# A change to a kernel

A Trainium2 kernel in raw Bass for eight cores. Each change is traced through the code before it is run; then its result is given, and at the end why.

## The reference

~~~python
import numpy as np
import jax
import jax.numpy as jnp
def _softmax(x, axis=-1):
    return jax.nn.softmax(x, axis=axis)
def _gelu(x):
    return jax.nn.gelu(x, approximate=True)
def _silu(x):
    return jax.nn.silu(x)
def _sigmoid(x):
    return jax.nn.sigmoid(x)
def _layernorm(x, axis=-1, eps=1e-5):
    m = jnp.mean(x, axis=axis, keepdims=True)
    v = jnp.var(x, axis=axis, keepdims=True)
    return (x - m) / jnp.sqrt(v + eps)
def _scatter_add(tgt, idx, src, axis=0):
    return tgt.at[idx].add(src)
def _segment_sum(src, seg, n):
    return jax.ops.segment_sum(src, seg, n)
kernel_name = 'mk_conv_preact_d2_conv_nhwc384_e50372'
def setup_inputs(seed: int = 0):
    np.random.seed(seed)
    _w = jnp.asarray
    def _rec_inputs():
        import jax
        import jax.numpy as jnp
        _gk = jax.random.key(seed)
        x = -0.000357 + 1 * jax.random.normal(jax.random.fold_in(_gk, 1), (16, 56, 56, 384), jnp.float32)
        return x
    x = _rec_inputs()
    def _L0_conv_setup():
        import jax, jax.numpy as jnp
        import numpy as np
        SHIFT_SIZE = 5
        PAD = SHIFT_SIZE // 2
        def _shift_list(pad, C):
            base = list(range(-pad, pad + 1)) + list(range(pad - 1, -pad, -1))
            n = C // len(base) + 1
            return (base * n)[:C]
        def cycle_shift_vertical(x, pad):
            B, C, H, W = x.shape
            shifts = jnp.array(_shift_list(pad, C))
            padded = jnp.pad(x, ((0, 0), (0, 0), (pad, pad), (0, 0)))
            row_idx = pad + jnp.arange(H)[None, :] - shifts[:, None]
            return jnp.take_along_axis(padded, row_idx[None, :, :, None], axis=2)
        key = jax.random.key(seed)
        ks = jax.random.split(key, 11)
        B, H, W, C = (16, 56, 56, 384)
        Cq = C // 4
        s = lambda k, shp, fan: jax.random.normal(k, shp, jnp.float32) * (1.0 / np.sqrt(fan))
        return {'x': jax.random.normal(ks[0], (B, H, W, C), jnp.float32), 'w_h': s(ks[1], (C, C), C), 'b_h': jnp.zeros((C,), jnp.float32), 'w_c': s(ks[2], (C, C), C), 'b_c': jnp.zeros((C,), jnp.float32), 'w_r1': s(ks[3], (C, Cq), C), 'b_r1': jnp.zeros((Cq,), jnp.float32), 'w_r2': s(ks[4], (Cq, 3 * C), Cq), 'b_r2': jnp.zeros((3 * C,), jnp.float32), 'w_p': s(ks[5], (C, C), C), 'b_p': jnp.zeros((C,), jnp.float32)}
    _L0_conv_all = _L0_conv_setup()
    _L0_conv_in = {k: v for k, v in _L0_conv_all.items() if k in ('w_h', 'b_h', 'w_c', 'b_c', 'w_r1', 'b_r1', 'w_r2', 'b_r2', 'w_p', 'b_p', )}
    del _L0_conv_all
    def _L1_conv_setup():
        import jax, jax.numpy as jnp
        import numpy as np
        WINDOW = (1, 5, 20)
        FILL = 1.0
        def box_sum(x, axis, w):
            if w == 1:
                return x
            lo = w // 2
            hi = w - lo - 1
            xm = jnp.moveaxis(x, axis, -1)
            shp = xm.shape
            xr = xm.reshape(-1, 1, shp[-1])
            k = jnp.ones((1, 1, w), x.dtype)
            y = jax.lax.conv_general_dilated(xr, k, window_strides=(1,), padding=[(lo, hi)])
            return jnp.moveaxis(y.reshape(shp), -1, axis)
        key = jax.random.key(seed)
        x = jax.random.normal(key, (2, 256, 256, 384), dtype=jnp.float32)
        return {'x': x}
    _L1_conv_all = _L1_conv_setup()
    _L1_conv_in = {k: v for k, v in _L1_conv_all.items() if k in ()}
    del _L1_conv_all
    return {
        "x": x,
        "L0_conv_w_h": _L0_conv_in["w_h"],
        "L0_conv_b_h": _L0_conv_in["b_h"],
        "L0_conv_w_c": _L0_conv_in["w_c"],
        "L0_conv_b_c": _L0_conv_in["b_c"],
        "L0_conv_w_r1": _L0_conv_in["w_r1"],
        "L0_conv_b_r1": _L0_conv_in["b_r1"],
        "L0_conv_w_r2": _L0_conv_in["w_r2"],
        "L0_conv_b_r2": _L0_conv_in["b_r2"],
        "L0_conv_w_p": _L0_conv_in["w_p"],
        "L0_conv_b_p": _L0_conv_in["b_p"],
    }
def reference(x, L0_conv_w_h, L0_conv_b_h, L0_conv_w_c, L0_conv_b_c, L0_conv_w_r1, L0_conv_b_r1, L0_conv_w_r2, L0_conv_b_r2, L0_conv_w_p, L0_conv_b_p):
    import jax
    import jax.numpy as jnp
    def _L0_conv_ref(x, w_h, b_h, w_c, b_c, w_r1, b_r1, w_r2, b_r2, w_p, b_p):
        import jax, jax.numpy as jnp
        import numpy as np
        SHIFT_SIZE = 5
        PAD = SHIFT_SIZE // 2
        def _shift_list(pad, C):
            base = list(range(-pad, pad + 1)) + list(range(pad - 1, -pad, -1))
            n = C // len(base) + 1
            return (base * n)[:C]
        def cycle_shift_vertical(x, pad):
            B, C, H, W = x.shape
            shifts = jnp.array(_shift_list(pad, C))
            padded = jnp.pad(x, ((0, 0), (0, 0), (pad, pad), (0, 0)))
            row_idx = pad + jnp.arange(H)[None, :] - shifts[:, None]
            return jnp.take_along_axis(padded, row_idx[None, :, :, None], axis=2)
        B, H, W, C = x.shape
        xs = cycle_shift_vertical(jnp.transpose(x, (0, 3, 1, 2)), PAD)
        xs = jnp.transpose(xs, (0, 2, 3, 1))
        x_h = xs @ w_h + b_h
        x_w = x_h
        x_c = x @ w_c + b_c
        a = jnp.mean(x_h + x_w + x_c, axis=(1, 2))
        a = jax.nn.gelu(a @ w_r1 + b_r1, approximate=False) @ w_r2 + b_r2
        a = a.reshape(B, C, 3).transpose(2, 0, 1)
        a = jax.nn.softmax(a, axis=0)[:, :, None, None, :]
        out = x_h * a[0] + x_w * a[1] + x_c * a[2]
        return out @ w_p + b_p
    def _L1_conv_ref(x):
        import jax, jax.numpy as jnp
        import numpy as np
        WINDOW = (1, 5, 20)
        FILL = 1.0
        def box_sum(x, axis, w):
            if w == 1:
                return x
            lo = w // 2
            hi = w - lo - 1
            xm = jnp.moveaxis(x, axis, -1)
            shp = xm.shape
            xr = xm.reshape(-1, 1, shp[-1])
            k = jnp.ones((1, 1, w), x.dtype)
            y = jax.lax.conv_general_dilated(xr, k, window_strides=(1,), padding=[(lo, hi)])
            return jnp.moveaxis(y.reshape(shp), -1, axis)
        w0, w1, w2 = WINDOW
        s = box_sum(box_sum(x, 1, w0), 2, w1)
        num = box_sum(s * s, 3, w2)
        d = box_sum(box_sum(box_sum(x * x, 1, w0), 2, w1), 3, w2)
        c0 = box_sum(jnp.ones((x.shape[1],), x.dtype), 0, w0)
        c1 = box_sum(jnp.ones((x.shape[2],), x.dtype), 0, w1)
        norm = c0[:, None] * c1[None, :]
        denum = d * norm[None, :, :, None]
        return jnp.nan_to_num(num / denum, nan=FILL)
    def _gn(v, G=32, eps=1e-5):
        B_, H_, W_, C_ = v.shape
        g = v.reshape(B_, H_, W_, G, C_ // G)
        m = jnp.mean(g, axis=(1, 2, 4), keepdims=True)
        s = jnp.var(g, axis=(1, 2, 4), keepdims=True)
        return ((g - m) / jnp.sqrt(s + eps)).reshape(v.shape)
    def _ln_c(v, eps=1e-6):
        m = jnp.mean(v, axis=-1, keepdims=True)
        s = jnp.var(v, axis=-1, keepdims=True)
        return (v - m) / jnp.sqrt(s + eps)
    def _ln_t(v, eps=1e-5):
        m = jnp.mean(v, axis=-1, keepdims=True)
        s = jnp.var(v, axis=-1, keepdims=True)
        return (v - m) / jnp.sqrt(s + eps)
    def _to_tokens(v):
        B_, H_, W_, C_ = v.shape
        return v.reshape(B_, H_ * W_, C_)
    def _from_tokens(t, like):
        return t.reshape(like.shape)
    x = x + _L0_conv_ref(_gn(x), L0_conv_w_h, L0_conv_b_h, L0_conv_w_c, L0_conv_b_c, L0_conv_w_r1, L0_conv_b_r1, L0_conv_w_r2, L0_conv_b_r2, L0_conv_w_p, L0_conv_b_p)
    x = x + _L1_conv_ref(_gn(x))
    return x
_drawn_inputs = setup_inputs
def setup_inputs(seed=0):
    import zlib
    import numpy as np
    out = dict(_drawn_inputs(seed))
    spreads = {'L0_conv_b_h': (0.0, 0.1),
     'L0_conv_b_c': (0.0, 0.1),
     'L0_conv_b_r1': (0.0, 0.523),
     'L0_conv_b_r2': (0.0, 0.1),
     'L0_conv_b_p': (0.0, 0.1)}
    factors = {}
    for name, (base, spread) in spreads.items():
        noise = np.random.default_rng([zlib.crc32(name.encode()), seed]).standard_normal(out[name].shape)
        drawn = base * np.exp(spread * noise) if base else spread * noise
        out[name] = jnp.asarray(drawn.astype(out[name].dtype))
    for name, factor in factors.items():
        out[name] = (out[name] * factor).astype(out[name].dtype)
    return out
~~~

## The kernel

This version passes the check below. Parts that the changes do not touch are left out, as marked.

~~~python
import numpy as np
import concourse.bass as bass
from concourse import mybir
from contextlib import ExitStack
WINDOW_W, WINDOW_C = 5, 20
LOW, HIGH = WINDOW_C // 2, WINDOW_C - WINDOW_C // 2 - 1
SHIFT_PERIOD = 8
SHIFTS = (-2, -1, 0, 1, 2, 1, 0, -1)
MOVED = tuple(r for r in range(SHIFT_PERIOD) if SHIFTS[r])
STILL = tuple(r for r in range(SHIFT_PERIOD) if not SHIFTS[r])
GROUPS = 32
EPS = 1e-5
TINY = 2.0 ** -63
P = 128
CORES = 8
ERF_TOP = (-2.72614225801306e-10, 2.77068142495902e-08, -2.10102402082508e-06, -5.69250639462346e-05,
           -7.34990630326855e-04, -2.95459980854025e-03, -1.60960333262415e-02)
ERF_LOW = (0.0, 0.0, -1.45660718464996e-05, -2.13374055278905e-04, -1.68282697438203e-03,
           -7.37332916720468e-03, -1.42647390514189e-02)
def geometry(shape):
    B, H, W, C = shape
    g = dict(B=B, H=H, W=W, C=C, KT=C // P, NPX=H * W, ROWS=8)
    g["PITCH"] = W + 2
    g["CHUNKS"] = H // g["ROWS"]
    g["CPX"] = g["ROWS"] * W
    return g
def edge_rows(C):
    KT, rows, at = C // P, [], 0
    for k in range(KT - 1):
        rows.append((k, P - LOW, LOW, at))
        at += LOW
    for k in range(1, KT):
        rows.append((k, 0, HIGH, at))
        at += HIGH
    return rows, at
def channel_slabs(C):
    KT, each = C // P, P // SHIFT_PERIOD
    def block(t, r):
        return [t * P + q * SHIFT_PERIOD + r for q in range(each)]
    last = [block(KT - 1, r) for r in MOVED]
    more = SHIFT_PERIOD - len(MOVED)
    slabs = [sum([block(t, r) for r in MOVED] + last[more * t:more * (t + 1)], []) for t in range(KT - 1)]
    rest = sum(last[more * (KT - 1):], [])
    return slabs, rest, [c for c in range(C) if c % SHIFT_PERIOD in STILL]
def constant_blob(g):
    C, KT, W, H = g["C"], g["KT"], g["W"], g["H"]
    blobs, at = ([], []), {}
    def put(name, a, blob=0):
        full = np.zeros((P, a.shape[1]), np.float32)
        full[:a.shape[0]] = a
        n = sum(b.shape[1] for b in blobs[blob])
        blobs[blob].append(full)
        at[name] = (n, n + a.shape[1])
# ... lines 54 to 60 left out
    slabs, rest, _ = channel_slabs(C)
# ... lines 62 to 67 left out
    rows, _ = edge_rows(C)
    for m in range(KT):
        edge = np.zeros((P, P))
# ... lines 71 to 92 left out
    def __init__(self, eng, sem, per_image, image):
        self.eng, self.sem, self.per, self.base, self.k = eng, sem, per_image, per_image * image, 0
    def __call__(self, ins):
        self.k += 1
        ins.then_inc(self.sem, 1)
    def settle(self):
        self.eng.wait_ge(self.sem, self.base + self.k)
    def then(self, ins):
        self(ins)
        self.settle()
    def end(self):
        assert self.k == self.per, (self.k, self.per)
def build(nc, g, at, xP, whT, whsT, wcT, w_p, w_r1, w_r2, vecs, blob, ones, outP):
    f32, f16, bf16 = mybir.dt.float32, mybir.dt.float16, mybir.dt.bfloat16
    ALU, ACT, AX = mybir.AluOpType, mybir.ActivationFunctionType, mybir.AxisListType
    B, H, W, C, KT, NPX = (g[k] for k in ("B", "H", "W", "C", "KT", "NPX"))
    ROWS, CHUNKS, CPX, PITCH = (g[k] for k in ("ROWS", "CHUNKS", "CPX", "PITCH"))
    assert B == 2
    CQ = w_r1.shape[1]
    BANK = 512
    HALO = 2 * W
    SLAB = ROWS * PITCH
    LEAD = WINDOW_W
    ROW = LEAD + SLAB
    WS = 64.0
    GM = KT * CHUNKS
    NF = 2 * KT
    SLOT = (0, 1, 2, 0, 1, 2, 1)
    SLOTS = 3
    USES = [SLOT.count(s) for s in range(SLOTS)]
    slabs, rest, still = channel_slabs(C)
    FULL, REST = len(slabs), len(rest)
    REST_K = 3 * REST
    NH = FULL * P + REST_K
    EACH = P // SHIFT_PERIOD
    STILL_AT, STILL_STEP = STILL[0], STILL[1] - STILL[0]
    XG0, XG1, XH, XA = 14, 15, 12, 10
    READS = ((0, 1, 2, 3, 4, 5, 6), (6, 5, 4, 0, 1, 2, 3))
    STAGED = (4, 5, 6)
    EDGES, EDGE_N = edge_rows(C)
    LOWROW = P // 2
    EDGE_K = LOWROW + EDGE_N
    x_v = xP.rearrange("b n p (t q) -> b n p t q", t=KT)
    out_v = outP.rearrange("b n p (t q) -> b n p t q", t=KT)
    ctx = ExitStack()
    with ctx:
        def sb(name, shape, dt=f32):
            return ctx.enter_context(nc.sbuf_tensor(name, shape, dt))
        def sem(name):
            return ctx.enter_context(nc.semaphore(name))
        cst = sb("cst", [P, blob.shape[1]])
        one16 = sb("one16", [P, 2 * ones.shape[1]], bf16)
        parts = dict(wh=KT * (NH + len(still)), wcc=2 * KT * C, wp16=KT * C, wr2=KT * P * 3, r_h=KT * CQ, r_c=KT * CQ)
        arena = sb("arena", [P, sum(parts.values())])
        def part_of_arena(name):
            a = 0
            for other, n in parts.items():
                if other == name:
                    return arena[:, a:a + n]
                a += n
# ... lines 153 to 171 left out
        x1 = sb("x1", [P, CHUNKS, KT, ROW])
        x1_flat = x1[:, :, :, :].rearrange("p c t n -> p (c t n)")
# ... lines 174 to 177 left out
        edge = sb("edge", [P, 2, 2, SLAB])
        def ratio_rows(flat):
            return flat.rearrange("p (t n) -> p t n", t=KT)
        ratios = [ratio_rows(a) for a in (
            w16[:, 0, :, :, :].rearrange("p f k c -> p (f k c)").bitcast(f32)[:, 0:KT * ROW],
            xin[:, :, :, :].rearrange("p s t q -> p (s t q)")[:, 0:KT * ROW],
            stg_flat[:, KT * SLAB:KT * (SLAB + ROW)])]
# ... lines 185 to 226 left out
        lost = sb("lost", [P, KT])
        bias2 = sb("bias2", [P, KT])
        tinyc = sb("tinyc", [P, 1])
        ps_m = [ctx.enter_context(nc.psum_tensor(f"ps_m{s}", [P, BANK], f32)) for s in range(2)]
        ps_num = [ctx.enter_context(nc.psum_tensor(f"ps_num{s}", [P, BANK], f32)) for s in range(KT)]
        ps_den = [ctx.enter_context(nc.psum_tensor(f"ps_den{s}", [P, BANK], f32)) for s in range(2)]
        ps_p = ctx.enter_context(nc.psum_tensor("ps_p", [P, BANK], f32))
        fold_ps = [*ps_num, *ps_den]
        spare_edge = sh[:, :, :, :].rearrange("p s k n -> p (s k n)")
        E_N = 2 * SLAB
        second = ratio_rows(spare_edge[:, 4 * E_N:4 * E_N + 2 * KT * ROW].bitcast(f32))
        def squares(done):
            return second if done >= CHUNKS and (done - CHUNKS) % 2 == 0 else xq
        def squares_last(done):
            return max((d + 1 for d in range(done) if squares(d) is squares(done)), default=0)
# ... lines 242 to 246 left out
        def buffer(done):
            return buffers[done % 2 if done < CHUNKS else (2, 3, 1, 0)[(done - CHUNKS) % 4]]
        def window_sums(done):
            return buffer(done)[0][:, 0, :, :] if done < CHUNKS else image1_sums[done - CHUNKS]
        def last_use(done):
            return max((d for d in range(done) if buffer(d)[0] is buffer(done)[0]), default=None)
        def lent(t, start, n, parts=P):
            return x1_flat[0:parts, t * NPX + start:t * NPX + start + n]
        def by_tile(a):
            return a.rearrange("p (t n) -> p t n", t=KT)
        wh_in, wp_in = (by_tile(lent(n, 0, KT * C)) for n in range(2))
        wr1 = by_tile(lent(0, 2 * KT * C, KT * CQ))
        def k(name, parts=P):
            a, b = at[name]
            return cst[0:parts, a:b]
        def k16(name):
            a, b = at[name]
            return one16[:, a:b]
# ... lines 265 to 271 left out
        def rows_of(a, lead):
            return a[:, lead:lead + SLAB].rearrange("p (r w) -> p r w", w=PITCH)[:, :, 0:W]
        def high(a):
            return a.bitcast(bf16).rearrange("p (n h) -> p n h", h=2)[:, :, 1]
        def windows(a):
            return a.rearrange("p (r w) -> p r w", w=PITCH)[:, :, WINDOW_W // 2:WINDOW_W // 2 + W]
        def shifted(eng, slot, times):
            eng.wait_ge(s_sh[slot], 16 * len(MOVES) * times)
            eng.wait_ge(s_shr[slot], 16 * len(REST_MOVES) * times)
        def folded(c):
            return (REST_K if c == FULL else P), (KT + c if c < KT else c - KT)
        def staged(img, d):
            return img > 0 and d in STAGED
        def x_chunk(img, d, part):
            if staged(img, d):
                return stg[:, STAGED.index(d), :, part, :]
            return hl[:, :, part, HALO + d * CPX:HALO + (d + 1) * CPX]
        def x_loaded(img, c):
            return xin[:, c % 2, :, :] if img else first_x[c]
        def x1_rows(kt, c):
            return rows_of(x1[:, c, kt, :], LEAD)
        def ratio_tile(done, n):
            return rows_of(ratio(done)[:, n, :], LEAD)
        def pixels(bank):
            return bank.rearrange("p (r w) -> p r w", w=W)
        def ratio(done):
            return ratios[done % len(ratios)]
        s_const = sem("small_const_loaded")
# ... lines 300 to 307 left out
        s_one = sem("zeros_and_ones_loaded")
# ... lines 309 to 359 left out
        s_me = sem("x1_written")
# ... lines 361 to 368 left out
        s_tap = sem("cut_windows_scaled")
        s_sq = sem("sums_squared")
        s_e = [sem(f"edges_copied{b}") for b in range(2)]
        s_el = sem("edges_low_written")
        s_den = sem("den_ready")
        s_num = sem("num_ready")
        s_ln = sem("log_written")
        s_rec = sem("reciprocal_written")
        s_rat = sem("ratio_written")
        s_st = [sem(f"x1_stored{c}") for c in range(CHUNKS)]
        s_acc = [sem(f"ratio_added{b}") for b in range(len(ratios))]
        s_last = sem("last_ratio_added")
        def wait(eng, s, value):
            if value > 0:
                eng.wait_ge(s, value)
        ROUND_READ = ("read:0 read:1 read:2 read:3 read:4 read:5 read:6 moments0 lost norm0 hidden gate bias",)
        ROUND_FOLD = ("fold:0 late:5 fold:1 late:6 fold:2 fold:3 fold:4 fold:5",)
        ROUND_FIRST = (
# ... lines 387 to 394 left out
        ROUND_BOTH = (
            "staged moments1 fold:0 fold:1 norm1 square:0 fold:2 fold:3 fix:0 fold:4 fold:5 clear ssq:0 energy:0 edges:0 "
            "square:1 project:0.0 keep:0.0 project:0.1 keep:0.1 fix:1 edge:0 energy:1 ssq:1 edges:1 project:0.2 keep:0.2 "
            "window:0@2",
        ) + tuple(
            f"tile:{c}.0 tile:{c}.1 tile:{c}.2 window:{c + 2} square:{c + 2} project:{c + 1}.0 keep:{c + 1}.0 "
            f"edge:{c + 1} fix:{c + 2} energy:{c + 2} project:{c + 1}.1 keep:{c + 1}.1 ssq:{c + 2} edges:{c + 2} "
            f"project:{c + 1}.2 keep:{c + 1}.2 window:{c + 1}@2"
            for c in range(CHUNKS - 1))
        LEFT = CHUNKS - 1
        ROUND_LAST = (
            f"moments1 tile:{LEFT}.0@1 norm1 square:0 fix:0 tile:{LEFT}.1@1 ssq:0 energy:0 edges:0 square:1 "
            f"tile:{LEFT}.2@1 fix:1 energy:1 ssq:1 edges:1 square:2 edge:0 fix:2",
        ) + tuple(f"energy:{c + 2} tile:{c}.0 ssq:{c + 2} edges:{c + 2} tile:{c}.1 tile:{c}.2 square:{c + 3} "
                  f"edge:{c + 1} fix:{c + 3}" for c in range(CHUNKS))
        BY_CHUNK = ("square", "window", "fix", "ssq", "energy", "edges", "edge", "tile")
        def items(words, i):
            for word in " ".join(words).split():
                word, _, img = word.partition("@")
                what, _, at_ = word.partition(":")
                c, _, n = at_.partition(".")
                c, n = int(c or 0), int(n or 0)
                if what not in BY_CHUNK or c < CHUNKS:
                    yield (what, c, n), int(img or i)
        def rounds(do):
            for words, i in ((ROUND_READ, -1), (ROUND_FOLD, 0), (ROUND_FIRST, 0), (ROUND_BOTH, 1), (ROUND_LAST, 2)):
                for it, img in items(words, i):
                    do(it, img)
        EARLY = 2
        BY_POOL = (0, 1, 2, 4)
        LATE = (5, 6)
        LAST_SLAB = [name for name in at if name.startswith("slab")][-1]
        block = ctx.enter_context(nc.Block())
        def shift(eng, i, c, moves, ready):
            same = [d for d in range(CHUNKS) if SLOT[d] == SLOT[c]]
            prev = [d for d in same if d < c]
            if prev:
                eng.wait_ge(s_mm, GM * i + KT * (prev[-1] + 1))
            elif i:
                eng.wait_ge(s_mm, GM * (i - 1) + KT * (same[-1] + 1))
            for place, row, parts, tiles, src_parts in moves:
                a = HALO + c * CPX - SHIFTS[place] * W
                eng.dma_start(sh[row:row + EACH, SLOT[c], parts, 2:2 + CPX],
                              hl[place:P:SHIFT_PERIOD, tiles, src_parts, a:a + CPX]).then_inc(ready[SLOT[c]], 16)
        MOVES, REST_MOVES = [], []
        for j, place in enumerate(MOVED):
# ... lines 441 to 468 left out
        def _(sp):
            def load_x(c):
                sp.dma_start(first_x[c], x_v[0, READS[0][c]]).then_inc(s_x0[c], 16)
            def load_w(dst, src, ready):
                sp.dma_start(dst, src.rearrange("(t p) n -> p t n", p=P)).then_inc(ready, 16)
            def load_ones(first, last, ready):
                a, b = at[first][0], at[last][1]
                sp.dma_start(one16[:, a:b].bitcast(f32), ones[:, a // 2:b // 2]).then_inc(ready, 16)
            for c in range(4):
                load_x(c)
            load_w(wh_in, whT, s_w)
            load_w(wr1, w_r1, s_w)
            load_x(4)
            small = at["small"][1]
            sp.dma_start(cst[:, 0:small], blob[:, 0:small]).then_inc(s_const, 16)
            sp.dma_start(vec[:, :], vecs).then_inc(s_vec, 16)
            for c in range(5, CHUNKS):
                load_x(c)
            load_ones("group00", LAST_SLAB, s_one)
            load_w(wc[:, :, :], wcT, s_wc)
            sp.dma_start(wr2, w_r2.rearrange("p (s n) -> p s n", s=3)).then_inc(s_w2, 16)
            load_w(wp_in, w_p, s_wp)
            load_w(wh[:, :, :], whsT, s_ws)
            sp.dma_start(cst[:, small:], blob[:, small:]).then_inc(s_big, 16)
            load_ones("edge0", f"edge{KT - 1}", s_edge)
            def do(it, i):
                what, c, n = it
                if what == "read" and i >= 0 and c + 2 < CHUNKS:
                    img = i + 1
                    sp.wait_ge(s_pf, CHUNKS * img + c + 1)
                    sp.dma_start(xin[:, c % 2, :, :], x_v[img, READS[img][c + 2]]).then_inc(s_x[c % 2], 16)
                elif what == "fold" and i == 0 and c == NF - 1:
                    sp.wait_ge(s_f, NF)
                    for r in range(2):
                        sp.dma_start(xin[:, r, :, :], x_v[1, READS[1][r]]).then_inc(s_x[r], 16)
                elif what == "staged":
                    sp.wait_ge(s_mm, GM * i)
                    for m, d in enumerate(STAGED):
                        a = HALO + d * CPX
                        sp.dma_start(hl[:, :, :, a:a + CPX], stg[:, m, :, :, :]).then_inc(s_stc, 16)
                elif what == "edges":
                    done = CHUNKS * (i - 1) + c
                    if i == B:
                        sp.wait_ge(s_zero, 3 + 1 + 2)
                    wait(sp, s_el, done - 1)
                    sp.wait_ge(s_sq, done + 1)
                    sp.wait_ge(s_tap, done + 1)
                    for kt, first, count, row in EDGES:
                        sp.dma_start(buffer(done)[1][row:row + count, :, :],
                                     buffer(done)[0][first:first + count, :, kt, :]).then_inc(s_e[done % 2], 16)
                elif what == "keep" and n == KT - 1:
                    sp.wait_ge(s_me, GM * i + KT * (c + 1))
                    sp.dma_start(out_v[i, c], x1[:, c, :, :]).then_inc(s_st[c], 16)
                shifts(sp, what, c, n, i, MOVES, s_sh)
            rounds(do)
            for c in range(CHUNKS):
                sp.wait_ge(s_st[c], 16 * B)
            for b in range(len(ratios)):
                sp.wait_ge(s_acc[b], 16 * len(range(b, CHUNKS * B - 1, len(ratios))))
            sp.wait_ge(s_last, 16 * KT)
        @block.gpsimd
        def _(pool):
            def clear_pads(a, done):
                nc.gpsimd.memset(a[:, :, 0:LEAD], 0.0).then_inc(done, 1)
                nc.gpsimd.memset(a[:, :, LEAD:ROW].rearrange("p m (r w) -> p m r w", w=PITCH)[:, :, :, W:PITCH],
                                 0.0).then_inc(done, 1)
            nc.gpsimd.memset(tinyc[:, :], TINY).then_inc(s_zero, 1)
            nc.gpsimd.memset(xq[:, :, :], 0.0).then_inc(s_zero, 1)
            nc.gpsimd.memset(edge[:, :, :, :], 0.0).then_inc(s_zero, 1)
            def do(it, i):
                what, c, n = it
                if what == "moments1" and i == B:
                    pool.wait_ge(s_mm, GM * B)
                    for free in [second, *(ed for _, ed in buffers[2:])]:
                        nc.gpsimd.memset(free, 0.0).then_inc(s_zero, 1)
                elif what == "clear":
                    pool.wait_ge(s_mm, GM)
                    pool.wait_ge(s_f, NF * B)
                    pool.wait_ge(s_stc, 16 * len(STAGED))
                    for r in ratios:
                        clear_pads(r, s_rz)
                elif what == "tile" and CHUNKS * (i - 1) + c == CHUNKS * B - 1:
                    done = CHUNKS * (i - 1) + c
                    pool.wait_ge(s_rat, KT * done + n + 1)
                    pool.wait_ge(s_st[c], 16 * i)
                    pool.dma_start(out_v[i - 1, c][:, n, :], ratio(done)[:, n, :], accum_op=ALU.add).then_inc(s_last, 16)
                elif what == "tile" and n == KT - 1:
                    done = CHUNKS * (i - 1) + c
                    pool.wait_ge(s_rat, KT * (done + 1))
                    pool.wait_ge(s_st[c], 16 * i)
                    pool.dma_start(out_v[i - 1, c], ratio(done), accum_op=ALU.add).then_inc(s_acc[done % len(ratios)], 16)
                elif what == "read" and i < 0:
                    if c in BY_POOL:
                        pool.wait_ge(s_hi, c + 1)
                        nc.gpsimd.tensor_tensor(x_chunk(0, READS[0][c], 1), first_x[c], x_chunk(0, READS[0][c], 0),
                                                ALU.subtract).then_inc(s_pl, 1)
                elif what == "gate" and i < 0:
                    pool.wait_ge(s_sR, 3)
                    pool.wait_ge(s_wlo, 1)
                    clear_pads(x1[:, :, :, :].rearrange("p c t n -> p (c t) n"), s_x1z)
                shifts(pool, what, c, n, i, REST_MOVES, s_shr)
            rounds(do)
        def rstd_start(act, s_v, s_l, s_r, var, lnv, rs, i):
            act.wait_ge(s_v, i + 1)
            nc.scalar.activation(lnv[:, :], var[:, :], ACT.Ln).then_inc(s_l, 1)
            act.wait_ge(s_l, i + 1)
            nc.scalar.activation(rs[:, :], lnv[:, :], ACT.Exp, scale=-0.5).then_inc(s_r, 1)
        @block.scalar
        def _(act):
            nc.scalar.preload_act_table_set("natural_log_exp_and_others")
            def branch(s, dst, f):
                act.wait_ge(s_sR, 1 + 2 * s)
                nc.scalar.activation(dst[:, :, :], by_tile(ps_num[s][:, 0:KT * CQ]), ACT.Copy,
                                     scale=f).then_inc(s_rw, 1)
            def do(it, i):
                what, c, n = it
                if what == "norm0":
# ... lines 586 to 588 left out
                    if img:
                        act.wait_ge(s_mm, GM * i + KT)
                        for s in range(SLOTS):
                            shifted(act, s, USES[s] * img)
# ... lines 593 to 671 left out
                elif what == "ssq":
                    done = CHUNKS * (i - 1) + c
                    act.wait_ge(s_fix, done + 1)
                    if i == B:
                        act.wait_ge(s_mm, GM * B)
                        if last_use(done) is not None:
                            act.wait_ge(s_num, KT * (last_use(done) + 1))
                    for kt in range(KT):
                        ins = nc.scalar.activation(buffer(done)[0][:, 0, kt, :], window_sums(done)[:, kt, :], ACT.Square,
                                                   bias=nb5[:, kt:kt + 1], scale=rs1[:, kt:kt + 1])
                    ins.then_inc(s_sq, 1)
                elif what == "tile":
                    done = CHUNKS * (i - 1) + c
                    m = KT * done + n
                    act.wait_ge(s_den, m + 1)
                    if n == 0:
                        if done == 0:
                            act.wait_ge(s_rz, len(ratios) * 2)
                        wait(act, s_acc[done % len(ratios)], 16 * (done // len(ratios)))
                    r = ratio_tile(done, n)
                    nc.scalar.activation(r, pixels(ps_den[m % 2][:, 0:CPX]), ACT.Ln, bias=tinyc[:, :],
                                         scale=float(WINDOW_W)).then_inc(s_ln, 1)
                    act.wait_ge(s_ln, m + 1)
                    nc.scalar.activation(r, r, ACT.Exp, scale=-1.0).then_inc(s_rec, 1)
            act.wait_ge(s_zero, 3)
            rounds(do)
        def newton(step, var, rs, tmp):
            step.then(nc.vector.tensor_tensor(tmp[:, :], rs[:, :], rs[:, :], ALU.mult))
            step.then(nc.vector.scalar_tensor_tensor(tmp[:, :], var[:, :], -0.5, tmp[:, :], ALU.mult, ALU.mult))
            step.then(nc.vector.scalar_tensor_tensor(rs[:, :], tmp[:, :], 1.5, rs[:, :], ALU.add, ALU.mult))
        @block.vector
        def _(dve):
            chains = {}
            def bias_sum():
                dve.wait_ge(s_vec, 16)
                nc.vector.tensor_scalar(bias2[:, :], cols[:, 0, :], 2.0, None, ALU.mult).then_inc(s_sRc, 1)
                dve.wait_ge(s_sRc, 1)
                nc.vector.tensor_tensor(bias2[:, :], bias2[:, :], cols[:, 1, :], ALU.add).then_inc(s_sRc, 1)
            def setup():
                dve.wait_ge(s_sR, 2)
                nc.vector.tensor_tensor(hconst[:, :], hc_ps, br1[:, :], ALU.add).then_inc(s_sRc, 1)
                dve.wait_ge(s_sRc, 3)
            def in_parts(step, mp):
                halves = high(mp[:, :, :, :].rearrange("p t k s -> p (t k s)")).rearrange(
                    "p (t k s) -> p t k s", k=3, s=2)
                step.then(nc.vector.tensor_tensor(mp[:, :, 1, :], mp[:, :, 0, :], halves[:, :, 0, :], ALU.subtract))
                return nc.vector.tensor_tensor(mp[:, :, 2, :], mp[:, :, 1, :], halves[:, :, 1, :], ALU.subtract)
            def joined(step, gs, ps, share):
                step.then(nc.vector.tensor_reduce(gs[:, :, :], ps.rearrange("p m (k s) -> p m s k", s=2), AX.X,
                                                  ALU.add))
                step.then(nc.vector.tensor_scalar(gs[:, :, :], gs[:, :, :], share, None, ALU.mult))
            def moments(step, st, mp, tmp):
                for kt in range(KT):
                    ins = nc.vector.bn_aggr(mp[:, kt, 0, :], st[:, kt, :, :].rearrange("p c s -> p (c s)"))
                step.then(ins)
                step.then(nc.vector.tensor_tensor(tmp[:, 0:KT], mp[:, :, 0, 0], mp[:, :, 0, 0], ALU.mult))
                step.then(nc.vector.tensor_tensor(mp[:, :, 0, 1], mp[:, :, 0, 1], tmp[:, 0:KT], ALU.add))
            def do(it, i):
# ... lines 730 to 938 left out
                elif what == "energy":
                    done = CHUNKS * (i - 1) + c
                    dve.wait_ge(s_q, done + 1)
                    if i == B:
                        dve.wait_ge(s_mm, GM * B)
                        if last_use(done) is not None:
                            dve.wait_ge(s_num, KT * (last_use(done) + 1))
                    for kt in range(KT):
                        nc.vector.tensor_tensor_scan(buffer(done)[0][:, 1, kt, :], squares(done)[:, kt, LEAD:ROW],
# ... lines 948 to 951 left out
                    for side in range(2):
                        a = WINDOW_W // 2 + side * (W - 2)
                        ins = nc.vector.tensor_tensor(
                            cut[:, :, :, a:a + 2], cut[:, :, :, a:a + 2],
                            k("taps")[:, 2 * side:2 * side + 2].unsqueeze(1).unsqueeze(1).to_broadcast(
                                [P, KT, ROWS, 2]), ALU.mult)
                    ins.then_inc(s_tap, 1)
                elif what == "edge":
                    done = CHUNKS * (i - 1) + c
                    dve.wait_ge(s_e[done % 2], 16 * len(EDGES) * (done // 2 + 1))
                    up, down = (buffer(done)[1][a:a + LOWROW, :, :].rearrange("p q n -> p (q n)") for a in (0, LOWROW))
                    nc.vector.tensor_tensor(high(down), up, high(up), ALU.subtract).then_inc(s_el, 1)
                elif what == "tile":
                    m = KT * (CHUNKS * (i - 1) + c) + n
                    dve.wait_ge(s_num, m + 1)
                    dve.wait_ge(s_rec, m + 1)
                    r = ratio_tile(CHUNKS * (i - 1) + c, n)
                    nc.vector.scalar_tensor_tensor(r, pixels(ps_num[n][:, 0:CPX]), TINY, r, ALU.add,
                                                   ALU.mult).then_inc(s_rat, 1)
            rounds(do)
        @block.tensor
        def _(pe):
            def group_moments(dst, mp, kinds):
                for q, (kind, m) in enumerate((kind, m) for kind in kinds for m in range(KT)):
                    near = [t for t in range(KT) if f"{kind}{t}{m}" in at]
                    for t in near:
                        last = nc.tensor.matmul(dst[:, q, :], k16(f"{kind}{t}{m}"),
                                                high(mp[:, t, :, :].rearrange("p k s -> p (k s)")),
                                                start=(t == near[0]), stop=(t == near[-1]))
                return last
            def branch(s, src):
                for n in range(KT):
                    for t in range(KT):
                        last = nc.tensor.matmul(ps_num[s][:, n * CQ:(n + 1) * CQ], src[:, t, n * P:(n + 1) * P],
                                                wr1[:, t, :], start=(t == 0), stop=(t == KT - 1))
                last.then_inc(s_sR, 1)
            def bank(done, n, q):
                return (ps_den[(KT * done + n) % 2] if q else ps_num[n])[:, 0:CPX]
            def own_channels(done, n, q):
                m = KT * done + n
                if q:
                    wait(pe, s_ln, m - 1)
                else:
                    wait(pe, s_rat, m - KT + 1)
                nc.tensor.matmul(bank(done, n, q), k("band32"), windows(buffer(done)[0][:, q, n, :]), start=True,
                                 stop=False)
            def near_channels(done, n, q):
                edges = buffer(done)[1]
                nc.tensor.matmul(bank(done, n, q), k16(f"edge{n}")[0:EDGE_K, :], windows(high(edges[0:EDGE_K, q, :])),
                                 start=False, stop=True).then_inc(s_den if q else s_num, 1)
            pe.wait_ge(s_w, 16 * 2)
            branch(0, wh_in)
            pe.wait_ge(s_sRc, 2)
            for t in range(KT):
                last = nc.tensor.matmul(hc_ps, wr1[:, t, :], bias2[:, t:t + 1], start=(t == 0), stop=(t == KT - 1))
            last.then_inc(s_sR, 1)
            def do(it, i):
                what, c, n = it
                if what == "norm0":
                    pe.wait_ge(s_one, 16)
                    pe.wait_ge(s_m0, i + 2)
                    group_moments(stat_ps, mp0, ("group", "slab")).then_inc(s_g0, 1)
                    if i < 0:
# ... lines 1015 to 1024 left out
                            last = nc.tensor.matmul(h_ps, r[:, t, :], hx[:, s, t:t + 1],
                                                    start=(s == 0 and t == 0), stop=(s == 1 and t == KT - 1))
                    last.then_inc(s_h, 1)
                elif what == "gate":
                    pe.wait_ge(s_gel, i + 2)
                    pe.wait_ge(s_w2, 16)
                    for m in range(KT):
                        for s in range(3):
                            last = nc.tensor.matmul(a_ps[:, m, s:s + 1], wr2[:, s, m * P:(m + 1) * P], gel[:, :],
                                                    start=True, stop=True)
                    last.then_inc(s_a, 1)
                elif what == "bias":
                    pe.wait_ge(s_wlo, 1)
                    pe.wait_ge(s_ca, XA * (i + 2))
                    for m in range(KT):
# ... lines 1040 to 1056 left out
                elif what == "project":
                    m = KT * c + n
                    wait(pe, s_me, GM * i + m - 1)
                    if n == 0:
                        nth = sum(1 for e in range(c) if SLOT[e] == SLOT[c])
# ... lines 1062 to 1082 left out
                elif what == "tile":
                    done = CHUNKS * (i - 1) + c
                    if n == 0:
                        pe.wait_ge(s_sq, done + 1)
                        pe.wait_ge(s_tap, done + 1)
                        if done == 0:
                            pe.wait_ge(s_fl, NF * B)
                            pe.wait_ge(s_big, 16)
                            pe.wait_ge(s_edge, 16)
                        for m in range(EARLY if done == CHUNKS else 0):
                            for q in (1, 0):
                                own_channels(done, m, q)
                        pe.wait_ge(s_el, done + 1)
                    for q in (1, 0):
                        if done != CHUNKS or n >= EARLY:
                            own_channels(done, n, q)
                        near_channels(done, n, q)
            rounds(do)
def kernel(x, L0_conv_w_h, L0_conv_b_h, L0_conv_w_c, L0_conv_b_c, L0_conv_w_r1, L0_conv_b_r1, L0_conv_w_r2,
           L0_conv_b_r2, L0_conv_w_p, L0_conv_b_p):
    import concourse.bacc as bacc
    from concourse.bass_utils import run_bass_kernel_spmd
    x = np.asarray(x)
    B, H, W, C = x.shape
    per = B // CORES
    g = geometry((per, H, W, C))
    (blob, ones), at = constant_blob(g)
    n, KT, q = g["CHUNKS"], g["KT"], g["CPX"]
    xP = x.reshape(B, n, q, KT, P).transpose(0, 1, 4, 3, 2).reshape(B, n, P, KT * q)
    slabs, rest, still = channel_slabs(C)
    in_slabs = np.array(sum(slabs, []) + 3 * rest + still)
    b_r1 = np.asarray(L0_conv_b_r1)
    vecs = [np.asarray(b).reshape(KT, P).T for b in (L0_conv_b_h, L0_conv_b_c, L0_conv_b_p)]
    vecs += [np.asarray(L0_conv_b_r2).reshape(KT, P, 3).transpose(1, 0, 2).reshape(P, KT * 3)]
    vecs += [np.pad(b_r1, (0, P - len(b_r1)))[:, None]]
    vecs = np.concatenate(vecs, 1)
    shared = dict(whT=np.asarray(L0_conv_w_h).T, whsT=np.asarray(L0_conv_w_h)[in_slabs].T,
                  wcT=np.asarray(L0_conv_w_c).T, w_p=L0_conv_w_p, w_r1=L0_conv_w_r1,
                  w_r2=np.asarray(L0_conv_w_r2).reshape(-1, C, 3).transpose(0, 2, 1).reshape(-1, 3 * C),
                  vecs=vecs, blob=blob, ones=ones)
    shared = {name: np.ascontiguousarray(a) for name, a in shared.items()}
    cores = [dict(xP=np.ascontiguousarray(xP[c * per:(c + 1) * per]), **shared) for c in range(CORES)]
    nc = bacc.Bacc("TRN2", target_bir_lowering=False, num_devices=CORES)
    args = {name: nc.dram_tensor(f"in_{name}", a.shape, mybir.dt.from_np(a.dtype), kind="ExternalInput").ap()
            for name, a in cores[0].items()}
    row = WINDOW_W + g["ROWS"] * g["PITCH"]
    args["outP"] = nc.dram_tensor("out_xP", (per, n, P, KT * row), mybir.dt.float32, kind="ExternalOutput").ap()
    build(nc, g, at, **args)
    arrays = [{f"in_{name}": a for name, a in one.items()} for one in cores]
    done = run_bass_kernel_spmd(nc, arrays, core_ids=list(range(CORES))).results
    outP = np.concatenate([done[c]["out_xP"] for c in range(CORES)], axis=0).reshape(B, n, P, KT, row)
    outP = outP[..., WINDOW_W:].reshape(B, n, P, KT, g["ROWS"], g["PITCH"])[..., :W]
    return np.ascontiguousarray(outP.transpose(0, 1, 4, 5, 3, 2)).reshape(B, H, W, C)
~~~

## The check

Each version is built for the chip and then run in the instruction-level simulator with its race detector on. The run must end, and the outputs must be finite and agree with the reference within bounds. A version can fail by a data race, a semaphore race, a deadlock, NaN or inf, wrong values, a read of memory that it has not written, or a refusal by the build. The simulator fills memory that was never written with NaN and refuses most reads of bytes that still belong to an earlier tile. The race detector takes semaphore waits and drains, with what follows from them, as order. Queue order serves between TensorE's matmuls and transposes, except in the row-tile case below; on another engine it does not order a compute instruction's write after an earlier compute instruction's read, whatever the distance. It also counts as data races, when nothing orders them, two engines on one PSUM bank and 32-partition quadrant, reads included; two matmuls from different row tiles of one tiling mode into one bank and quadrant; and two Pool instructions in which different Q7 cores both read or both write the same 16 partitions, the cores being counted from each operand's start partition. A wait on an engine's compute instruction covers its earlier compute instructions. Most reads of SBUF or PSUM bytes last written under another tensor's name are refused, padding included.

## Change 1, to the kernel above

~~~diff
--- before.py
+++ after.py
@@ -227,9 +227,12 @@
         lost = sb("lost", [P, KT])
         bias2 = sb("bias2", [P, KT])
         tinyc = sb("tinyc", [P, 1])
-        ps_m = [ctx.enter_context(nc.psum_tensor(f"ps_m{s}", [P, BANK], f32)) for s in range(2)]
-        ps_num = [ctx.enter_context(nc.psum_tensor(f"ps_num{s}", [P, BANK], f32)) for s in range(KT)]
-        ps_den = [ctx.enter_context(nc.psum_tensor(f"ps_den{s}", [P, BANK], f32)) for s in range(2)]
+        ps_md = ctx.enter_context(nc.psum_tensor("ps_md", [P, 4, BANK], f32))
+        ps_nums = ctx.enter_context(nc.psum_tensor("ps_nums", [P, KT, BANK], f32))
+        ps_m = [ps_md[:, s, :] for s in range(2)]
+        ps_den = [ps_md[:, 2 + s, :] for s in range(2)]
+        ps_num = [ps_nums[:, s, :] for s in range(KT)]
+        ps_dens = ps_md[:, 1:1 + KT, :]
         ps_p = ctx.enter_context(nc.psum_tensor("ps_p", [P, BANK], f32))
         fold_ps = [*ps_num, *ps_den]
         spare_edge = sh[:, :, :, :].rearrange("p s k n -> p (s k n)")
@@ -292,6 +295,10 @@
             return rows_of(x1[:, c, kt, :], LEAD)
         def ratio_tile(done, n):
             return rows_of(ratio(done)[:, n, :], LEAD)
+        def ratio_all(done):
+            return ratio(done)[:, :, LEAD:ROW].rearrange("p t (r w) -> p t r w", w=PITCH)[:, :, :, 0:W]
+        def all_pixels(banks):
+            return banks[:, :, 0:CPX].rearrange("p t (r w) -> p t r w", w=W)
         def pixels(bank):
             return bank.rearrange("p (r w) -> p r w", w=W)
         def ratio(done):
@@ -395,19 +402,20 @@
         ROUND_BOTH = (
             "staged moments1 fold:0 fold:1 norm1 square:0 fold:2 fold:3 fix:0 fold:4 fold:5 clear ssq:0 energy:0 edges:0 "
             "square:1 project:0.0 keep:0.0 project:0.1 keep:0.1 fix:1 edge:0 energy:1 ssq:1 edges:1 project:0.2 keep:0.2 "
-            "window:0@2",
+            "window:0@2 project:1.0 keep:1.0 project:1.1 keep:1.1 project:1.2 keep:1.2 window:1@2 edge:1",
         ) + tuple(
-            f"tile:{c}.0 tile:{c}.1 tile:{c}.2 window:{c + 2} square:{c + 2} project:{c + 1}.0 keep:{c + 1}.0 "
-            f"edge:{c + 1} fix:{c + 2} energy:{c + 2} project:{c + 1}.1 keep:{c + 1}.1 ssq:{c + 2} edges:{c + 2} "
-            f"project:{c + 1}.2 keep:{c + 1}.2 window:{c + 1}@2"
-            for c in range(CHUNKS - 1))
-        LEFT = CHUNKS - 1
+            f"tile:{c}.0 tile:{c}.1 tile:{c}.2 window:{c + 2} square:{c + 2} project:{c + 2}.0 keep:{c + 2}.0 "
+            f"fix:{c + 2} energy:{c + 2} project:{c + 2}.1 keep:{c + 2}.1 ssq:{c + 2} edges:{c + 2} "
+            f"project:{c + 2}.2 keep:{c + 2}.2 window:{c + 2}@2 edge:{c + 2}"
+            for c in range(CHUNKS - 2))
+        LEFT = CHUNKS - 2
         ROUND_LAST = (
-            f"moments1 tile:{LEFT}.0@1 norm1 square:0 fix:0 tile:{LEFT}.1@1 ssq:0 energy:0 edges:0 square:1 "
-            f"tile:{LEFT}.2@1 fix:1 energy:1 ssq:1 edges:1 square:2 edge:0 fix:2",
-        ) + tuple(f"energy:{c + 2} tile:{c}.0 ssq:{c + 2} edges:{c + 2} tile:{c}.1 tile:{c}.2 square:{c + 3} "
-                  f"edge:{c + 1} fix:{c + 3}" for c in range(CHUNKS))
-        BY_CHUNK = ("square", "window", "fix", "ssq", "energy", "edges", "edge", "tile")
+            f"moments1 tile:{LEFT}.0@1 tile:{LEFT}.1@1 norm1 square:0 tile:{LEFT}.2@1 tile:{LEFT + 1}.0@1 fix:0 fix:1 "
+            f"energy:0 ssq:0 edges:0 square:1 tile:{LEFT + 1}.1@1 tile:{LEFT + 1}.2@1 energy:1 ssq:1 edges:1 square:2 "
+            f"edge:0 fix:2",
+        ) + tuple(f"energy:{c + 2} dens:{c} nums:{c} logs:{c} edge:{c + 1} ssq:{c + 2} edges:{c + 2} ratio:{c} "
+                  f"fix:{c + 3} square:{c + 3}" for c in range(CHUNKS))
+        BY_CHUNK = ("square", "window", "fix", "ssq", "energy", "edges", "edge", "tile", "dens", "nums", "logs", "ratio")
         def items(words, i):
             for word in " ".join(words).split():
                 word, _, img = word.partition("@")
@@ -420,7 +428,6 @@
             for words, i in ((ROUND_READ, -1), (ROUND_FOLD, 0), (ROUND_FIRST, 0), (ROUND_BOTH, 1), (ROUND_LAST, 2)):
                 for it, img in items(words, i):
                     do(it, img)
-        EARLY = 2
         BY_POOL = (0, 1, 2, 4)
         LATE = (5, 6)
         LAST_SLAB = [name for name in at if name.startswith("slab")][-1]
@@ -547,16 +554,22 @@
                     pool.wait_ge(s_stc, 16 * len(STAGED))
                     for r in ratios:
                         clear_pads(r, s_rz)
-                elif what == "tile" and CHUNKS * (i - 1) + c == CHUNKS * B - 1:
-                    done = CHUNKS * (i - 1) + c
-                    pool.wait_ge(s_rat, KT * done + n + 1)
-                    pool.wait_ge(s_st[c], 16 * i)
-                    pool.dma_start(out_v[i - 1, c][:, n, :], ratio(done)[:, n, :], accum_op=ALU.add).then_inc(s_last, 16)
                 elif what == "tile" and n == KT - 1:
                     done = CHUNKS * (i - 1) + c
                     pool.wait_ge(s_rat, KT * (done + 1))
                     pool.wait_ge(s_st[c], 16 * i)
                     pool.dma_start(out_v[i - 1, c], ratio(done), accum_op=ALU.add).then_inc(s_acc[done % len(ratios)], 16)
+                elif what == "ratio":
+                    done = CHUNKS * (i - 1) + c
+                    pool.wait_ge(s_st[c], 16 * i)
+                    if c < CHUNKS - 1:
+                        pool.wait_ge(s_rat, GM + KT * (c + 1))
+                        pool.dma_start(out_v[i - 1, c], ratio(done),
+                                       accum_op=ALU.add).then_inc(s_acc[done % len(ratios)], 16)
+                    for kt in range(KT if c == CHUNKS - 1 else 0):
+                        pool.wait_ge(s_rat, GM + KT * c + kt + 1)
+                        pool.dma_start(out_v[i - 1, c][:, kt, :], ratio(done)[:, kt, :],
+                                       accum_op=ALU.add).then_inc(s_last, 16)
                 elif what == "read" and i < 0:
                     if c in BY_POOL:
                         pool.wait_ge(s_hi, c + 1)
@@ -692,6 +705,15 @@
                     nc.scalar.activation(r, pixels(ps_den[m % 2][:, 0:CPX]), ACT.Ln, bias=tinyc[:, :],
                                          scale=float(WINDOW_W)).then_inc(s_ln, 1)
                     act.wait_ge(s_ln, m + 1)
+                    nc.scalar.activation(r, r, ACT.Exp, scale=-1.0).then_inc(s_rec, 1)
+                elif what == "logs":
+                    done = CHUNKS * (i - 1) + c
+                    act.wait_ge(s_den, KT * (done + 1))
+                    act.wait_ge(s_acc[done % len(ratios)], 16 * (done // len(ratios)))
+                    r = ratio_all(done)
+                    nc.scalar.activation(r, all_pixels(ps_dens), ACT.Ln, bias=tinyc[:, :],
+                                         scale=float(WINDOW_W)).then_inc(s_ln, 1)
+                    act.wait_ge(s_ln, GM + c + 1)
                     nc.scalar.activation(r, r, ACT.Exp, scale=-1.0).then_inc(s_rec, 1)
             act.wait_ge(s_zero, 3)
             rounds(do)
@@ -968,6 +990,14 @@
                     r = ratio_tile(CHUNKS * (i - 1) + c, n)
                     nc.vector.scalar_tensor_tensor(r, pixels(ps_num[n][:, 0:CPX]), TINY, r, ALU.add,
                                                    ALU.mult).then_inc(s_rat, 1)
+                elif what == "ratio":
+                    done = CHUNKS * (i - 1) + c
+                    dve.wait_ge(s_num, KT * (done + 1))
+                    dve.wait_ge(s_rec, GM + c + 1)
+                    for n in range(KT):
+                        r = ratio_tile(done, n)
+                        nc.vector.scalar_tensor_tensor(r, pixels(ps_num[n][:, 0:CPX]), TINY, r, ALU.add,
+                                                       ALU.mult).then_inc(s_rat, 1)
             rounds(do)
         @block.tensor
         def _(pe):
@@ -986,12 +1016,14 @@
                                                 wr1[:, t, :], start=(t == 0), stop=(t == KT - 1))
                 last.then_inc(s_sR, 1)
             def bank(done, n, q):
-                return (ps_den[(KT * done + n) % 2] if q else ps_num[n])[:, 0:CPX]
+                if q:
+                    return (ps_dens[:, n, :] if done >= CHUNKS else ps_den[(KT * done + n) % 2])[:, 0:CPX]
+                return ps_num[n][:, 0:CPX]
             def own_channels(done, n, q):
                 m = KT * done + n
-                if q:
+                if done < CHUNKS and q:
                     wait(pe, s_ln, m - 1)
-                else:
+                elif done < CHUNKS:
                     wait(pe, s_rat, m - KT + 1)
                 nc.tensor.matmul(bank(done, n, q), k("band32"), windows(buffer(done)[0][:, q, n, :]), start=True,
                                  stop=False)
@@ -999,16 +1031,21 @@
                 edges = buffer(done)[1]
                 nc.tensor.matmul(bank(done, n, q), k16(f"edge{n}")[0:EDGE_K, :], windows(high(edges[0:EDGE_K, q, :])),
                                  start=False, stop=True).then_inc(s_den if q else s_num, 1)
+            def keep_busy(times, a):
+                for _ in range(times):
+                    nc.tensor.matmul(ps_m[0][:, 0:CPX], a[:, 0:P], a[:, P:P + CPX], start=True, stop=True)
             pe.wait_ge(s_w, 16 * 2)
             branch(0, wh_in)
+            keep_busy(14, high(x1_flat[:, 0:P + CPX]))
             pe.wait_ge(s_sRc, 2)
             for t in range(KT):
                 last = nc.tensor.matmul(hc_ps, wr1[:, t, :], bias2[:, t:t + 1], start=(t == 0), stop=(t == KT - 1))
             last.then_inc(s_sR, 1)
+            pe.wait_ge(s_one, 16)
+            keep_busy(10, one16)
             def do(it, i):
                 what, c, n = it
                 if what == "norm0":
-                    pe.wait_ge(s_one, 16)
                     pe.wait_ge(s_m0, i + 2)
                     group_moments(stat_ps, mp0, ("group", "slab")).then_inc(s_g0, 1)
                     if i < 0:
@@ -1025,6 +1062,8 @@
                             last = nc.tensor.matmul(h_ps, r[:, t, :], hx[:, s, t:t + 1],
                                                     start=(s == 0 and t == 0), stop=(s == 1 and t == KT - 1))
                     last.then_inc(s_h, 1)
+                    if i < 0:
+                        keep_busy(12, one16)
                 elif what == "gate":
                     pe.wait_ge(s_gel, i + 2)
                     pe.wait_ge(s_w2, 16)
@@ -1033,6 +1072,8 @@
                             last = nc.tensor.matmul(a_ps[:, m, s:s + 1], wr2[:, s, m * P:(m + 1) * P], gel[:, :],
                                                     start=True, stop=True)
                     last.then_inc(s_a, 1)
+                    if i < 0:
+                        keep_busy(10, one16)
                 elif what == "bias":
                     pe.wait_ge(s_wlo, 1)
                     pe.wait_ge(s_ca, XA * (i + 2))
@@ -1089,14 +1130,29 @@
                             pe.wait_ge(s_fl, NF * B)
                             pe.wait_ge(s_big, 16)
                             pe.wait_ge(s_edge, 16)
-                        for m in range(EARLY if done == CHUNKS else 0):
-                            for q in (1, 0):
-                                own_channels(done, m, q)
                         pe.wait_ge(s_el, done + 1)
                     for q in (1, 0):
-                        if done != CHUNKS or n >= EARLY:
-                            own_channels(done, n, q)
+                        own_channels(done, n, q)
                         near_channels(done, n, q)
+                elif what == "dens":
+                    done = CHUNKS * (i - 1) + c
+                    pe.wait_ge(s_tap, done + 1)
+                    if c == 0:
+                        pe.wait_ge(s_me, GM * B)
+                    pe.wait_ge(s_ln, GM + c)
+                    for n in range(KT):
+                        own_channels(done, n, 1)
+                    pe.wait_ge(s_el, done + 1)
+                    for n in range(KT):
+                        near_channels(done, n, 1)
+                elif what == "nums":
+                    done = CHUNKS * (i - 1) + c
+                    pe.wait_ge(s_sq, done + 1)
+                    pe.wait_ge(s_rat, GM + KT * c)
+                    for n in range(KT):
+                        own_channels(done, n, 0)
+                    for n in range(KT):
+                        near_channels(done, n, 0)
             rounds(do)
 def kernel(x, L0_conv_w_h, L0_conv_b_h, L0_conv_w_c, L0_conv_b_c, L0_conv_w_r1, L0_conv_b_r1, L0_conv_w_r2,
            L0_conv_b_r2, L0_conv_w_p, L0_conv_b_p):
~~~

### Trace

1. The diff in order.
 - PSUM: `ps_m`, `ps_den` become slices of `ps_md` (4 banks), `ps_num` of `ps_nums` (3). `ps_dens` is `ps_md` banks 1 to 3.
 - Views `ratio_all`, `all_pixels`.
 - `ROUND_BOTH` runs project/keep one chunk further ahead. `ROUND_LAST` gets `dens`, `nums`, `logs`, `ratio`. `EARLY` goes.
 - Pool: the accumulating DMA of image 1 moves to `ratio` (`s_acc`, `s_last`).
 - ACT: `logs` handles three tiles at once (`s_ln`, `s_rec`).
 - DVE: `ratio` (`s_rat`).
 - PE: `bank`, `own_channels`, `keep_busy`, an earlier `s_one` wait, `dens`, `nums`.

2. Sizes. KT=3, CHUNKS=7, GM=21, CPX=448, ROW=469, B=2. Banks are 4+3+1=8, as 2+3+2+1 before. `ps_dens` is old `ps_m[1]`, `ps_den[0]`, `ps_den[1]`. Each matmul stays in one bank. The `Ln` reads [128,3,8,56] with steps 512, 56, 1 over three banks. The Trainium skill's "Advanced Engine Details and Errata" says that one instruction may read several PSUM banks. Its output has steps 469, 58, 1, so both operands have the same shape and three free dims.

3. Item coverage. Projects 0 and 1 are in the header, then c+2 for c=0..4 gives 2..6. `window@2` covers 0..6. `edge`: 0, 1, then 2..6. Tiles of image 0: 0..4, then LEFT=5 and 6 in `ROUND_LAST`. `dens/nums/logs/ratio` run for c=0..6, and `BY_CHUNK` drops anything above. Nothing is missing or doubled.

4. Is `ps_m[1]` free at `dens:0`? `pe.wait_ge(s_me, GM * B)` is 42, meaning every keep evacuated. `s_ln >= 21` means all 21 `Ln` reads of image 0 ended, so both `ps_den` banks are free. For c=3, `s_ln >= 24` is 21 + logs 0..2; c=6 needs 27. `nums:c` waits `s_rat >= 21+3c`: 21, 30, 39. These values match one `s_ln` and three `s_rat` increments per chunk. No engine shares a bank with PE here.

5. Accumulation: three own matmuls with `start=True` open three different banks, then three near ones with `start=False` close them. The zero region is a bank, so no group clears another.

6. Consumer counts. `logs:0`: `s_den >= 24`, which is 21+3. Its own `s_ln` wait is 22. DVE `ratio:0` waits `s_num >= 24`, `s_rec >= 22`. c=6: `s_den` 42, `s_ln` 28, `s_rec` 28. Pool: c=0 waits `s_rat >= 24`; c=6 waits 40, 41, 42. All are reachable.

7. Ratio buffer reuse. `logs` for done=7 waits `s_acc[1] >= 32`: dones 1 and 4. done=13 waits 64: 1, 4, 7, 10. The final SP wait counts range(b,13,3), and dones 0..12 still go to `s_acc`, done 13 to `s_last` with 48. The DRAM store of image 1 is waited by `s_st[c] >= 32`. Pads come from `clear`.

8. Operands of `dens`/`nums`. Half q=1 is covered by `s_tap`, q=0 by `s_sq`, edges by `s_el` (which follows `s_e`). Buffer reuse: `energy:4` (done 11) shares with done 7 and waits `s_num >= 24`; the PE increment at `nums:0` also covers the preceding `dens:0`. `ssq:4` waits the same. SP's copy waits both `s_sq` and `s_tap`, hence follows. done 9 shares with 5 (18), done 10 with 6 (21).

9. Could one `s_e` threshold be met by another copy? edges of done 9 follow `wait(sp, s_el, 8)`, so `edge` of done 7 has passed. edges of done 8 need `s_el >= 7`, given by edge 6 in `ROUND_BOTH`. No aliasing.

10. Deadlock in `ROUND_LAST`, c=2: DVE `energy:4` needs `nums:0` and square 4 (ACT, end of c=1). PE `dens:2` needs tap 2 and `s_el >= 10`, that is edge 2, run by DVE in c=1. ACT `logs:2` needs dens. DVE edge 3 needs edges 3 from c=1. ACT `ssq:4` needs fix 4, from c=1. `ratio:2` needs `logs:2`. All dependencies point backward. c=0: edge 0, fix 2 and square 2 are in the header. Header: `energy:0` needs square 0, which ACT issues before tile 5.2; `ssq:0` needs fix 0 after DVE's tile 6.0, whose ACT part precedes. No cycle.

11. Image 0 buffers with the new order. Window 2 on DVE still follows DVE's tile 0, which waited `s_num >= 3`, and `ssq:2` waits `s_fix >= 3`. `energy:2` also follows tile 0. The earlier edge 1 writes the other parity and tile 0 needs only `s_el >= 1`.

12. Keep of image 1 overwrites `x1` chunk c+2, last read by `window:c+2` and `square:c+2` of image 0. Before, `energy:c+1` stood ahead of `keep:c+1`; now `energy:2` and `fix:2` follow `keep:2.0`. Should keep have relied on those waits, a write-after-read race would open. The keep and square code is left out on ACT and DVE, so this stays a risk, not a finding. `ssq` and `energy` themselves read sums and squares, not `x1`.

13. The shifts' triggering items are left out (`shifts`). If bound to project/keep items, their position relative to project is unchanged. The printed `shift` waits only on earlier `s_mm` values, so the visible part gives no cycle.

14. `keep_busy(14, high(x1_flat[:, 0:576]))` reads `wh_in` bytes (1152 floats), loaded under `s_w >= 32`. Pool overwrites `x1` pads only after `s_sR >= 3`, a later PE increment. Operands are bf16 [128,128] and [128,448], output in one bank.

15. `keep_busy(..., one16)` reads columns 0..575. `load_ones` fills from `group00` to the last slab; `constant_blob` is partly left out, but the groups precede `edge` in the printed order and each block is 128 wide. The `s_one` wait now stands before; SP issues that DMA with no wait ahead, so no hang. The target is `ps_m[0]`. Which banks hold `hc_ps`, `h_ps`, `a_ps` is left out; a conflict would need one in that bank. Printed code reads `ps_m[0]` nowhere in setup.

16. Weighing: all printed counts, banks and buffers close. The riskiest printed access is `dens:0` writing old `ps_m[1]`, closed by `pe.wait_ge(s_me, GM * B)`. The remaining risk is an unseen keep guard or an unseen small PSUM view, either of which would show as a data race. The forecast is a pass.

Verdict before the run: it passes the check (chance of passing: 66 in 100).

### Result

The version passed the check. It also gave the right result on a Trainium2 chip.

## Why change 1 passed

A near version produced NaN or inf:

~~~text
NonfiniteError: x1 has 21 nan elements, 0.128173828125%
~~~

From that version to this one:

~~~diff
--- before.py
+++ after.py
@@ -1037,5 +1037,5 @@
             pe.wait_ge(s_w, 16 * 2)
             branch(0, wh_in)
-            keep_busy(10, x1_flat[:, 0:C].bitcast(bf16))
+            keep_busy(14, high(x1_flat[:, 0:P + CPX]))
             pe.wait_ge(s_sRc, 2)
             for t in range(KT):
@@ -1043,5 +1043,5 @@
             last.then_inc(s_sR, 1)
             pe.wait_ge(s_one, 16)
-            keep_busy(8, one16)
+            keep_busy(10, one16)
             def do(it, i):
                 what, c, n = it
@@ -1064,5 +1064,5 @@
                     last.then_inc(s_h, 1)
                     if i < 0:
-                        keep_busy(10, one16)
+                        keep_busy(12, one16)
                 elif what == "gate":
                     pe.wait_ge(s_gel, i + 2)
@@ -1074,5 +1074,5 @@
                     last.then_inc(s_a, 1)
                     if i < 0:
-                        keep_busy(8, one16)
+                        keep_busy(10, one16)
                 elif what == "bias":
                     pe.wait_ge(s_wlo, 1)
~~~

The easiest place to break is the first dummy matmul: `keep_busy(14, high(x1_flat[:, 0:P + CPX]))` multiplies float32 weight bytes lent from `x1` as bf16. `high` bitcasts and keeps index 1 of each pair, the upper half of each float32. That half has the sign, the whole exponent and the top mantissa bits, so a finite weight stays finite. Its 576 columns lie inside the 1152 floats of `wh_in`, loaded under `pe.wait_ge(s_w, 16 * 2)`.

The near version passed `x1_flat[:, 0:C].bitcast(bf16)`, so even columns were lower mantissa halves. Arbitrary bits there can form an all-ones bf16 exponent with a nonzero mantissa, which is NaN. The message fits: 21 elements at 0.128173828125% is 21 of 16384, that is 128 by 128, the size of `a[:, 0:P]`. Half of those columns, 8192 elements, are lower halves. The changed `keep_busy` counts do not alter any value.

The rule is code arithmetic plus the message: the simulator stops on a nonfinite matmul operand even when the product is unused.

At `dens:0` the new use of the old `ps_m[1]` bank is held by `pe.wait_ge(s_me, GM * B)`.

The trace in hindsight. The forecast was right. Steps 4 to 10 carried it, with the counts of `s_ln`, `s_rat`, `s_acc`, `s_el` and the ratio buffers; recounted, they hold. Step 14 checked who wrote the bytes, the wait and the shape, but not what values the bf16 view yields, which is where the near version failed. Steps 11, 12, 13 and 15 rested on left-out lines: the engine and guards of window and keep, the trigger of `shifts`, the 128-wide blocks of `one16`, and the banks of `hc_ps`, `h_ps` and `a_ps`. The pass settles for the simulator that none of them makes a race or an unwritten read.

To carry over. When added dummy matmuls read float32 data through a bf16 view, check which half of each word the view keeps, because lower halves can encode NaN even if the result is never used.
